# Rescheduling the last gate-weight transposes of group 0 and the second-layernorm scale of the last token group

A Trainium2 kernel in raw Bass, reviewed for correctness before it was run.

## The reference

~~~python
import numpy as np
import jax
import jax.numpy as jnp
def _softmax(x, axis=-1):
    return jax.nn.softmax(x, axis=axis)
def _gelu(x):
    return jax.nn.gelu(x, approximate=True)
def _silu(x):
    return jax.nn.silu(x)
def _sigmoid(x):
    return jax.nn.sigmoid(x)
def _layernorm(x, axis=-1, eps=1e-05):
    m = jnp.mean(x, axis=axis, keepdims=True)
    v = jnp.var(x, axis=axis, keepdims=True)
    return (x - m) / jnp.sqrt(v + eps)
def _scatter_add(tgt, idx, src, axis=0):
    return tgt.at[idx].add(src)
def _segment_sum(src, seg, n):
    return jax.ops.segment_sum(src, seg, n)
kernel_name = 'mk_xattn_ffn_d1_seqx_r2_62bb82'
def setup_inputs(seed: int=0):
    np.random.seed(seed)
    _w = jnp.asarray
    def _rec_inputs():
        import jax
        import jax.numpy as jnp
        _rk = jax.random.key(seed)
        x = 7.22e-05 + 1 * jax.random.normal(jax.random.fold_in(_rk, 1), (2, 2048, 512), jnp.float32)
        _lenS = 2048 - jax.random.randint(jax.random.fold_in(_rk, 7), (2,), 0, max(1, 2048 // 4) + 1, jnp.int32)
        _lenS2 = 128 - jax.random.randint(jax.random.fold_in(_rk, 8), (2,), 0, max(1, 128 // 4) + 1, jnp.int32)
        _ctx_1024P = jax.random.normal(jax.random.fold_in(_rk, 11), (2, 16, 512), jnp.float32)
        _ctx_1024c = jax.random.dirichlet(jax.random.fold_in(_rk, 511), 0.3 * jnp.ones((16,), jnp.float32), (2, 128))
        _ctx_1024t = jnp.einsum('bsk,bkd->bsd', _ctx_1024c, _ctx_1024P)
        _ctx_1024t = _ctx_1024t * jax.lax.rsqrt(jnp.mean(jnp.square(_ctx_1024t)) + 1e-12) * 0.953939
        ctx_1024 = 4.13588e-05 + 0.999923 * (_ctx_1024t + 0.3 * jax.random.normal(jax.random.fold_in(_rk, 611), (2, 128, 512), jnp.float32))
        return (x, ctx_1024)
    x, ctx_1024 = _rec_inputs()
    def _L0_xattn_setup():
        import jax, jax.numpy as jnp
        import numpy as np
        EMBED_DIM = 512
        B, QL, KL = (4, 1024, 1024)
        key = jax.random.key(seed)
        k1, k2, k3, k4 = jax.random.split(key, 4)
        hidden_states = jax.random.normal(k1, (B, QL, EMBED_DIM), dtype=jnp.float32)
        decoder_hidden_states = jax.random.normal(k2, (B, KL, EMBED_DIM), dtype=jnp.float32)
        Wq = jax.random.normal(k3, (EMBED_DIM, EMBED_DIM), dtype=jnp.float32) * (1.0 / np.sqrt(EMBED_DIM))
        Wkv = jax.random.normal(k4, (EMBED_DIM, 2 * EMBED_DIM), dtype=jnp.float32) * (1.0 / np.sqrt(EMBED_DIM))
        return {'hidden_states': hidden_states, 'decoder_hidden_states': decoder_hidden_states, 'Wq': Wq, 'Wkv': Wkv}
    _L0_xattn_all = _L0_xattn_setup()
    _L0_xattn_in = {k: v for k, v in _L0_xattn_all.items() if k in ('Wq', 'Wkv')}
    del _L0_xattn_all
    def _L0_ffn_setup():
        import jax, jax.numpy as jnp
        import numpy as np
        BLOCK = 32
        W_BITS = 4
        ACT_BITS = 16
        def act_qdq(x):
            qmax = 2.0 ** (ACT_BITS - 1) - 1.0
            scale = jnp.maximum(jnp.max(jnp.abs(x)) / qmax, 1e-12)
            return jnp.clip(jnp.round(x / scale), -qmax - 1.0, qmax) * scale
        def fixed_qdq_u16(x):
            scale = 1.0 / 65536.0
            return jnp.clip(jnp.round(x / scale), 0.0, 65535.0) * scale
        def lpbq_dequant(w):
            O, I = w.shape
            qmax = 2.0 ** (W_BITS - 1) - 1.0
            wb = w.reshape(O, I // BLOCK, BLOCK)
            s = jnp.maximum(jnp.max(jnp.abs(wb), axis=-1, keepdims=True) / qmax, 1e-12)
            wq = jnp.clip(jnp.round(wb / s), -qmax - 1.0, qmax) * s
            return wq.reshape(O, I)
        key = jax.random.key(seed)
        k1, k2, k3, k4 = jax.random.split(key, 4)
        B, S, H, I = (2, 2048, 512, 1536)
        x = jax.random.normal(k1, (B, S, H), jnp.float32)
        w_gate = jax.random.normal(k2, (I, H), jnp.float32) * 0.02
        w_up = jax.random.normal(k3, (I, H), jnp.float32) * 0.02
        w_down = jax.random.normal(k4, (H, I), jnp.float32) * 0.02
        return {'x': x, 'w_gate': w_gate, 'w_up': w_up, 'w_down': w_down}
    _L0_ffn_all = _L0_ffn_setup()
    _L0_ffn_in = {k: v for k, v in _L0_ffn_all.items() if k in ('w_gate', 'w_up', 'w_down')}
    del _L0_ffn_all
    return {'x': x, 'ctx_1024': ctx_1024, 'L0_xattn_Wq': _L0_xattn_in['Wq'], 'L0_xattn_Wkv': _L0_xattn_in['Wkv'], 'L0_ffn_w_gate': _L0_ffn_in['w_gate'], 'L0_ffn_w_up': _L0_ffn_in['w_up'], 'L0_ffn_w_down': _L0_ffn_in['w_down']}
def reference(x, ctx_1024, L0_xattn_Wq, L0_xattn_Wkv, L0_ffn_w_gate, L0_ffn_w_up, L0_ffn_w_down):
    import jax
    import jax.numpy as jnp
    def _L0_xattn_ref(hidden_states, decoder_hidden_states, Wq, Wkv):
        import jax, jax.numpy as jnp
        import numpy as np
        EMBED_DIM = 512
        B, QL, KL = (4, 1024, 1024)
        d = Wq.shape[0]
        scale = 1.0 / np.sqrt(d)
        query = hidden_states @ Wq
        kv = decoder_hidden_states @ Wkv
        key, value = jnp.split(kv, 2, axis=-1)
        scores = jnp.einsum('bqd,bkd->bqk', query, key) * scale
        w = jax.nn.softmax(scores, axis=-1)
        return jnp.einsum('bqk,bkd->bqd', w, value)
    def _L0_ffn_ref(x, w_gate, w_up, w_down):
        import jax, jax.numpy as jnp
        import numpy as np
        BLOCK = 32
        W_BITS = 4
        ACT_BITS = 16
        def act_qdq(x):
            qmax = 2.0 ** (ACT_BITS - 1) - 1.0
            scale = jnp.maximum(jnp.max(jnp.abs(x)) / qmax, 1e-12)
            return jnp.clip(jnp.round(x / scale), -qmax - 1.0, qmax) * scale
        def fixed_qdq_u16(x):
            scale = 1.0 / 65536.0
            return jnp.clip(jnp.round(x / scale), 0.0, 65535.0) * scale
        def lpbq_dequant(w):
            O, I = w.shape
            qmax = 2.0 ** (W_BITS - 1) - 1.0
            wb = w.reshape(O, I // BLOCK, BLOCK)
            s = jnp.maximum(jnp.max(jnp.abs(wb), axis=-1, keepdims=True) / qmax, 1e-12)
            wq = jnp.clip(jnp.round(wb / s), -qmax - 1.0, qmax) * s
            return wq.reshape(O, I)
        x = act_qdq(x)
        up = act_qdq(x @ lpbq_dequant(w_up).T)
        gate = act_qdq(x @ lpbq_dequant(w_gate).T)
        sig = fixed_qdq_u16(jax.nn.sigmoid(gate))
        gate = act_qdq(gate * sig)
        o = act_qdq(gate * up)
        return o @ lpbq_dequant(w_down).T
    x = x + _L0_xattn_ref(_layernorm(x, axis=-1), ctx_1024, L0_xattn_Wq, L0_xattn_Wkv)
    x = x + _L0_ffn_ref(_layernorm(x, axis=-1), L0_ffn_w_gate, L0_ffn_w_up, L0_ffn_w_down)
    return x
_drawn_inputs = setup_inputs
def setup_inputs(seed=0):
    import zlib
    import numpy as np
    out = dict(_drawn_inputs(seed))
    spreads = {}
    factors = {}
    for name, (base, spread) in spreads.items():
        noise = np.random.default_rng([zlib.crc32(name.encode()), seed]).standard_normal(out[name].shape)
        drawn = base * np.exp(spread * noise) if base else spread * noise
        out[name] = jnp.asarray(drawn.astype(out[name].dtype))
    for name, factor in factors.items():
        out[name] = (out[name] * factor).astype(out[name].dtype)
    return out
~~~

## The kernel before

This version passed the check below.

Parts that the change does not touch are left out, as marked.

~~~python
from contextlib import ExitStack
import concourse.bass as bass
from concourse import mybir
P = 128
B, S, D = 2, 2048, 512
KV = 128
I = 1536
T = B * S
EPS = 1e-5
QMAX = 32767.0
TINY = 1e-12
BLK = 32
NG = T // 512
TI = 4
KC = D // P
OC = I // P
UPG = OC // 2
NU = NG * UPG
GPB = NG // B
UW = 1024
NBLK = OC * D // BLK
SCALE = float(D) ** -0.5
ROUND = 12582912.0
PV_LAG = TI + 3
X2_LAG = PV_LAG + 1
H_LAG = X2_LAG + TI + 3
W_SLOT = NG * TI + PV_LAG
W_BANK = (0, 1, 2, 3, 4, 5, 6, 2, 3, 4, 5, 6)
W_ORDER = (2, 3, 0, 1, 7, 8, 4, 5, 6, 9, 10, 11)
W_EARLY = 2
W_LAST = 9
LATE = (0, 2, 3, 1)
LATE_AT = {NG * TI + X2_LAG - 3: LATE[:1], NG * TI + X2_LAG - 1: LATE[1:2], NG * TI + X2_LAG: LATE[2:]}
PAIR_AT = {NG * TI + X2_LAG + 1: 21, NG * TI + X2_LAG + 2: 23, NG * TI + X2_LAG + 5: 25, NG * TI + X2_LAG + 6: 27}
def low_count(c):
    return W_ORDER.index(c) + 1
WTOP = 2048.0
H_ODD = TI * (NG // 2)
H_EVEN = TI * (NG // 2 - 1)
KEPT = 23
SHELF = (8, 9, 10, 11, 12, 13, 14, 22, 23, 2, 3, 4, 5, 6, 7, 1, 15, 16, 17, 18, 19, 20, 21)
BENCH = (0, 1, 2, 3, 0, 1, 2, 3, 4, 5, 0, 1, 2, 3, 4, 5, 6, 7, 0, 1, 2, 3, 4, 5, 8)
PARKED = 16
BACK = (9, 6, 7, 0, 1, 2, 3, 4, 5, 8, 10, 11, 9, 6, 7, 0)
TURN = tuple(range(10)) + tuple(range(39, 48)) + tuple(range(10, 39))
A_UNITS = 32
B_UNIT = 33
STAY = 42
HOLD = (1, 2, 3, 4, 5, 8, 0, 6, 7, 9, 10, 11, 12, 13, 14, 15)
N_LD = 8
# ... lines 51 to 54 left out
HALF = {tile_of(TURN[q]): half_of(q) for q in range(NU)}
WHOLE = (3, 4, 5, 6)
SPLIT = (7, 0, 1, 2)
NS = len(SPLIT) * UPG
LATE_SIGNS = 22
EARLY = (1, 3, 5, 7, 9, 11, 12, 13)
LOADS = EARLY + tuple(range(14, NU))
D1_SCALE = 2.0 ** -15
RING = 4
FAR = 40
POOL_HI = (9, 11, 15, 17, 21)
# ... lines 66 to 87 left out
SLOT, AFTER, PART, PART_AFTER, FREED = plan_bench()
# ... lines 89 to 93 left out
ALU = mybir.AluOpType
ACT = mybir.ActivationFunctionType
AX = mybir.AxisListType
RMAX = bass.bass_isa.ReduceOp.max
def need(eng, sem, value):
    if isinstance(value, int) and value <= 0:
        return
    eng.wait_ge(sem, value)
def build(nc, x, ctx_in, wq_in, wkv_in, wg_in, wu_in, wd_in, out):
    x_v = x.rearrange("b (p j i) d -> b j p (i d)", p=P, j=GPB, i=TI)
    out_v = out.rearrange("b (p j i) d -> b j p (i d)", p=P, j=GPB, i=TI)
    gate_d = nc.dram_tensor("gate_park", [NU, P, UW], F32).ap()
    up_d = nc.dram_tensor("up_park", [NU, P, UW], F32).ap()
    x2_d = nc.dram_tensor("x2_park", [NG, P, TI * D], F32).ap()
    wd_d = nc.dram_tensor("wdown_park", [P, 12288], F16).ap()
    sign_d = nc.dram_tensor("sign_park", [NU, P, UW], I16).ap()
    prod_d = nc.dram_tensor("product_park", [PARKED, P, UW], F32).ap()
    d1_d = nc.dram_tensor("first_park", [len(SPLIT), 2, P, UW], F32).ap()
    with ExitStack() as stack:
        def sem(name):
            return stack.enter_context(nc.semaphore(name))
        big = stack.enter_context(nc.sbuf_tensor("big", [P, 51200], F32))
        small = stack.enter_context(nc.sbuf_tensor("small", [P, 1840], F32))
        ps = stack.enter_context(nc.psum_tensor("ps", [P, 8, 512], F32))
# ... lines 118 to 121 left out
        X = part(0, 16384).rearrange("p (g i d) -> p g i d", g=NG, i=TI)
        XT = part(0, 16384).bitcast(F16).rearrange("p (g l k t) -> p g l k t", g=NG, l=2, k=KC)
        HT0 = 16384
        H = part(HT0, 16384).rearrange("p (g i d) -> p g i d", g=NG, i=TI)
        ctx_sb = part(HT0 + 4096, 1024).rearrange("p (b d) -> p b d", b=B)
        ctxT = part(HT0 + 5120, 1024).rearrange("p (k b s) -> p k b s", k=KC, b=B)
        KT = part(HT0 + 6144, 1024).rearrange("p (k s) -> p k s", k=KC)
# ... lines 129 to 131 left out
        gate_out = part(HT0, 2048).rearrange("p (s w) -> p s w", s=2)
        wd_prep = part(HT0 + 2048, 6144).bitcast(F16).rearrange("p (l c n) -> p l c n", l=2, c=OC)
        W_NAT = part(HT0 + 8 * UW, 6144).bitcast(F16).rearrange("p (l w) -> p l w", l=2)
        def natural(l, m, c):
# ... lines 136 to 138 left out
        WG = part(32768, 6144).bitcast(F16).rearrange("p (l k o) -> p l k o", l=2, k=KC)
        WN = part(38912, 6144)
        U0 = 45056
        WU = part(U0, 6144).bitcast(F16).rearrange("p (l k o) -> p l k o", l=2, k=KC)
        WD_FIRST = cut(0, 1024).bitcast(F16).rearrange("p (l c n) -> p l c n", l=2, c=2)
        WD = part(U0, 6144).bitcast(F16).rearrange("p (l c n) -> p l c n", l=2, c=OC)
        M = part(U0, 1024).rearrange("p (k b s) -> p k b s", k=KC, b=B)
        V = part(U0 + 1024, 1024).rearrange("p (b d) -> p b d", b=B)
# ... lines 147 to 153 left out
        Q = part(HT0, 24576).bitcast(I16).rearrange("p (h w) -> p h w", h=NU)
# ... lines 155 to 196 left out
        bn = cut(0, 192).rearrange("p (n s) -> p n s", n=32)
        ve = cut(256, 32)
        rs1 = cut(288, 32)
        nmax = cut(320, 32)
# ... lines 201 to 204 left out
        ssq = cut(224, 32)
        rs2 = cut(448, 32)
        ve1 = cut(1504, 32)
        smax = cut(480, 32)
        mv = cut(1800, 16).rearrange("p (n s) -> p n s", n=8)
        wmean = cut(1816, 4)
        half = cut(512, 32)
        bmax = cut(544, 192)
        binv = cut(736, 192)
# ... lines 214 to 237 left out
        pt_mm, pt_ev, av_mm, x2_d_s = sem("pt_mm"), sem("pt_ev"), sem("av_mm"), sem("x2_done")
        bn1_d, mv1_d, negm_d, ssq_d, ve2_d, rs2_d, h2_d = (sem(n) for n in
                                                           ("bn1_d", "mv1_d", "negm_d", "ssq_d", "ve2_d", "rs2_d", "h2_d"))
        ht_mm, ht_ev, hcol_d, x2_st = sem("ht_mm"), sem("ht_ev"), sem("hcol_d"), sem("x2_st")
        w_blk, w_inv, w_rnd, w_deq = sem("w_blk"), sem("w_inv"), sem("w_rnd"), sem("w_deq")
# ... lines 243 to 247 left out
        xinv_d, hq_d, hhi_d, hlo_d = sem("xinv_d"), sem("hq_d"), sem("hhi_d"), sem("hlo_d")
        g_mm, g_ev, g_mx = sem("g_mm"), sem("g_ev"), sem("g_mx")
        g_st = [sem("g_st0"), sem("g_st1")]
        u_mm, u_ev, u_mx = sem("u_mm"), sem("u_ev"), sem("u_mx")
# ... lines 252 to 307 left out
                high_given(eng, c // 2)
        def d1_stored(eng, m):
            eng.wait_ge(d1_st, 16 * m + 16)
        @block.sync
        def _(sp):
            sp.dma_start(ctx_sb, ctx_in.rearrange("b s d -> s b d")).then_inc(ctx_ld, 16)
            sp.dma_start(wq, wq_in.rearrange("(k p) n -> p k n", p=P)).then_inc(wq_ld, 16)
            sp.dma_start(wkv[:, :, 0:D], wkv_in.rearrange("(k p) n -> p k n", p=P)[:, :, 0:D]).then_inc(wk_ld, 16)
            sp.dma_start(wkv[:, :, D:2 * D], wkv_in.rearrange("(k p) n -> p k n", p=P)[:, :, D:2 * D]).then_inc(wv_ld, 16)
            for g in range(NG):
                sp.dma_start(X[:, g].rearrange("p i d -> p (i d)"), x_v[g // GPB, g % GPB]).then_inc(x_ld[g], 16)
                if 1 <= g < 3:
                    g = g - 1
                    c = slice(g * OC // 2, (g + 1) * OC // 2)
                    sp.dma_start(WN.rearrange("p (c d) -> p c d", c=OC)[:, c],
                                 wg_in.rearrange("(c p) d -> p c d", p=P)[:, c]).then_inc(wg_ld[g], 16)
            with nc.sync.Fori(0, NG) as g:
                sp.wait_ge(x2_d_s, TI * g + TI)
                sp.dma_start(x2_d[g], X[:, g].rearrange("p i d -> p (i d)")).then_inc(x2_st, 16)
            def turn_up_weights(l, k):
                sp.dma_start(WU[:, l, k].rearrange("p (c o) -> p c o", c=OC), W_NAT[:, l, k * I:(k + 1) * I],
                             transpose=True).then_inc(wu_turned, 16)
            def turn_down_weights(l, h):
                sp.dma_start(wd_prep[:, l, :, h * P:(h + 1) * P], W_NAT[:, l, h * I:(h + 1) * I],
                             transpose=True).then_inc(wd_turned, 16)
            def turn_half(u):
                g = u // 2 + 1
                turned = hx[:, g % 2].rearrange("p (k i t) -> p k i t", k=KC, i=TI)
                if u % 2 == 0:
                    sp.wait_ge(hq_d, KC + g)
                    need(sp, hlo_d, KC + g - 2 if g > 2 else 0)
                for i in range(u % 2 * 2, u % 2 * 2 + 2):
                    sp.dma_start(turned[:, :, i], hq[:, g % 2, i * D:(i + 1) * D],
                                 transpose=True).then_inc((wd_turned, wu_turned)[g % 2], 16)
            def park_gate(g):
                for n in range(UPG):
                    if g == 0 and n == 3:
                        sp.wait_ge(wt_lo, OC)
                        sp.dma_start(WN.rearrange("p (c d) -> p c d", c=OC),
                                     wu_in.rearrange("(c p) d -> p c d", p=P)).then_inc(wn_ld[1], 16)
                    if g == 4 and n >= 2:
                        turn_up_weights(0, n - 2)
                        turn_up_weights(1, n - 2)
                    if g == 6 and 2 <= n:
                        sp.wait_ge(wt_lo, 2 * OC + 3 * n - 3)
                        turn_down_weights(0, n - 2)
                        turn_down_weights(1, n - 2)
                    sp.wait_ge(g_ev, g * UPG + n + 1)
                    sp.dma_start(gate_d[g * UPG + n], gate_out[:, n % 2]).then_inc(g_st[n % 2], 16)
                    sp.wait_ge(sign_ev, g * UPG + n + 1)
                    sp.dma_start(sign_d[g * UPG + n], (sign_early if g < 3 else sign_late)[:, n % 2]).then_inc(sign_st[n % 2], 16)
                    if g * UPG + n < 2 * (NG - 1):
                        turn_half(g * UPG + n)
            for g in range(4):
                park_gate(g)
            sp.wait_ge(wt_lo, 2 * OC)
            sp.dma_start(WN.rearrange("p (h n) -> p h n", h=KC),
                         wd_in.rearrange("(h p) n -> p h n", p=P)).then_inc(wn_ld[2], 16)
            for g in range(4, NG - 1):
                park_gate(g)
            sp.wait_ge(wd_turned, 16 * (2 * KC + H_EVEN))
            sp.dma_start(wd_d, wd_prep.rearrange("p l c n -> p (l c n)")).then_inc(wd_st, 16)
            def fetch_gate(i):
                need(sp, g_ld[(i - 6) % N_LD], 16 * ((i - 6) // N_LD))
                sp.dma_start(place(i), gate_d[tile_of(i)]).then_inc(g_ld[(i - 6) % N_LD], 16)
            def park_sign(n):
                sp.wait_ge(sign_ev, n + 1)
                sp.dma_start(sign_d[n], sign_late[:, n % 2]).then_inc(sign_st[n % 2], 16)
            for s in range(2):
                sp.wait_ge(g_st[s], 16 * STAY // 2)
            for i in range(6, 9):
                fetch_gate(i)
            for n in range(STAY, STAY + 3):
# ... lines 381 to 452 left out
            for n in range(B_UNIT, NU):
# ... lines 454 to 465 left out
                if n == B_UNIT + 8:
                    sp.wait_ge(bact_d, NU // 2)
                    sp.wait_ge(bdve_d, NU // 2)
                    sp.dma_start(WD_FIRST, wd_d.rearrange("p (l c n) -> p l c n", l=2, c=OC)[:, :, 0:2]).then_inc(wd_ld[0], 16)
                    for c in EARLY[:3]:
                        fetch_up_c(c)
                park_up(n)
            sp.wait_ge(u_mm, NU + 1)
            wd_v = wd_d.rearrange("p (l c n) -> p l c n", l=2, c=OC)
            sp.wait_ge(wd_ld[0], 16)
            for n, r in enumerate((1, 2, 3, 4, 5, 0)):
# ... lines 477 to 565 left out
                store_out(NG - 2, r)
            g = SPLIT[-1]
            for i in range(TI):
                r, w = i // 2, slice(i % 2 * 512, i % 2 * 512 + 512)
                sp.wait_ge(fin_d, 2 * (NG - 1) + i + 1)
                sp.dma_start(out_v[g // GPB, g % GPB, :, i * 512:i * 512 + 512], x2_home(NG - 1, r)[:, w]).then_inc(out_st[r], 16)
            for r in range(2):
                sp.wait_ge(out_st[r], 16 * (NG + 1))
        @block.gpsimd
        def _(pool):
            pool.wait_ge(consts, 5)
            def rstd1(g):
                r = rs1[:, TI * g:TI * g + TI]
                pool.wait_ge(ve1_d, g + 1)
                nc.gpsimd.tensor_tensor(r, ve1[:, TI * g:TI * g + TI], half[:, TI * g:TI * g + TI],
                                        ALU.pow).then_inc(rs1_d, 1)
                pool.wait_ge(rs1_d, 2 * g + 1)
                nc.gpsimd.tensor_scalar(r, r, SCALE, 1.0, ALU.mult, ALU.mult).then_inc(rs1_d, 1)
            for g in range(2):
                rstd1(g)
            def all_max(k, src, dst):
                pool.wait_ge(col_max, k + 1)
                nc.gpsimd.partition_all_reduce(col[dst], col[src], P, RMAX).then_inc(col_all, 1)
            def quant_weights(at, blocks, base):
                w = WN[:, bass.ds(at * blocks * BLK, blocks * BLK)]
                wb = w.rearrange("p (n e) -> p n e", e=BLK)
                inv = binv[:, bass.ds(at * blocks, blocks)].unsqueeze(2).to_broadcast([P, blocks, BLK])
                scl = bscl[:, bass.ds(at * blocks, blocks)].unsqueeze(2).to_broadcast([P, blocks, BLK])
                nc.gpsimd.tensor_tensor(wb, wb, inv, ALU.mult).then_inc(w_inv, 1)
                pool.wait_ge(w_inv, base + at + 1)
                nc.gpsimd.tensor_scalar(w, w, ROUND, 1.0, ALU.add, ALU.mult).then_inc(w_rnd, 1)
                pool.wait_ge(w_rnd, 2 * base + 2 * at + 1)
                nc.gpsimd.tensor_scalar(w, w, -ROUND, 1.0, ALU.add, ALU.mult).then_inc(w_rnd, 1)
                pool.wait_ge(w_rnd, 2 * base + 2 * at + 2)
                nc.gpsimd.tensor_tensor(wb, wb, scl, ALU.mult).then_inc(w_deq, 1)
            def normalise(g):
                for r in (g, g + 1) if g + 2 == NG else (g,):
                    c = bass.ds(TI * r, TI)
                    pool.wait_ge(ve2_d, r + 1)
                    nc.gpsimd.tensor_tensor(rs2[:, c], ve[:, c], half[:, c], ALU.pow).then_inc(rs2_d, 1)
                pool.wait_ge(rs2_d, g + 1)
                for i in range(TI):
                    nc.gpsimd.tensor_scalar(H[:, g, i], X[:, g, i], negm[:, bass.ds(TI * g + i, 1)],
                                            rs2[:, bass.ds(TI * g + i, 1)], ALU.add, ALU.mult).then_inc(h2_d, 1)
            all_max(0, "wmx0", "wall0")
            pool.wait_ge(w_blk, 1)
            quant_weights(0, NBLK // 8, 0)
            rstd1(2)
            for at in (1, 2):
                quant_weights(at, NBLK // 8, 0)
            rstd1(3)
            for g in range(NG - 1):
                normalise(g)
                if g < 4:
                    rstd1(g + 4)
                if g < 4:
                    quant_weights(g + 3, NBLK // 8, 0)
            quant_weights(7, NBLK // 8, 0)
            all_max(2, "wmx1", "wall1")
            pool.wait_ge(w_blk, 2)
            for at in range(8):
                quant_weights(at, NBLK // 8, 8)
            all_max(3, "wmx2", "wall2")
            pool.wait_ge(w_blk, 3)
            for at in range(8):
                quant_weights(at, NBLK // 8, 16)
            all_max(4, "gmx", "gall")
            all_max(5, "smx", "sall")
            all_max(6, "umx", "uall")
            for t in POOL_HI:
                product_given(pool, t)
                if t in PART_AFTER:
                    slot_free(pool, PART_AFTER[t])
                nc.gpsimd.tensor_scalar(halves[:, PART[t]], seat(2 * t), D1_SCALE, 1.0, ALU.mult, ALU.mult).then_inc(pool_ph, 1)
            all_max(7, "omx", "oall")
        @block.tensor
        def _(pe):
            def turn(dst, src):
                return nc.tensor.transpose(dst, src, ident)
            pe.wait_ge(consts, 5)
            pe.wait_ge(ctx_ld, 16)
            for b in range(B):
                for k in range(KC):
                    mm = turn(ps[:, b, k * P:(k + 1) * P], ctx_sb[:, b, k * P:(k + 1) * P])
                mm.then_inc(pro_mm, 1)
            pe.wait_ge(wq_ld, 16)
            for k in range(KC):
                for m in range(KC):
# ... lines 654 to 682 left out
            NT = NG * TI
# ... lines 684 to 711 left out
            def turn_h(n):
# ... lines 713 to 716 left out
                mm.then_inc(ht_mm, 1)
            def turn_weights(c):
                bank = W_BANK[c]
                pe.wait_ge(w_deq, (2 * c + 4) // 3)
                if bank == 4 and c < 5:
                    pe.wait_ge(pt_ev, NG)
                if bank > 4 and c < 7:
                    pe.wait_ge(x2_d_s, NT + bank - 6)
                if bank in W_BANK[:c]:
                    pe.wait_ge(wt_lo, low_count(W_BANK.index(bank)))
                for k in range(KC):
                    mm = turn(ps[:, bank, k * P:(k + 1) * P], WN[:, c * D + k * P:c * D + (k + 1) * P])
                mm.then_inc(wt_mm, 1)
            turn_x(0)
            pe.wait_ge(pro_ev, 12)
            for n in range(W_SLOT + W_LAST):
                if n + 1 < NT:
                    turn_x(n + 1)
                if n % TI == 2 and TI <= n < NT + TI:
                    turn_p(n // TI - 1)
                if n < NT:
                    scores(n)
                if PV_LAG <= n < NT + PV_LAG:
                    attend(n - PV_LAG)
                if W_SLOT <= n < W_SLOT + W_LAST:
                    if n == W_SLOT:
                        pe.wait_ge(xt_ev, NT)
                        pe.wait_ge(exp_d, NT)
                    turn_weights(n - W_SLOT)
                if H_LAG <= n < TI + H_LAG:
                    turn_h(n - H_LAG)
            def keep_warm(count, square, width, bank):
                for _ in range(count):
                    nc.tensor.matmul(ps[0:width, bank, 0:width], square, square, start=True, stop=True)
            keep_warm(4, ident, P, 7)
            pe.wait_ge(col_max, 2)
            nc.tensor.transpose(ps[0:1, 7, 0:P], col["hmx"], ident).then_inc(ht_mm, 1)
            pe.wait_ge(ht_ev, TI + 1)
            nc.tensor.transpose(col["hall"], h_row, ident[0:1, 0:1]).then_inc(col_all, 1)
            def unit(w, g, n, done):
                for j in range(2):
                    o = (2 * n + j) * P
                    for k in range(KC):
                        if done is g_mm and isinstance(g, int) and g + n + j == 0:
                            pe.wait_ge(hlo_d, k + 1)
                        for a, b in ((0, 0), (1, 0), (0, 1)):
                            mm = nc.tensor.matmul(ps[:, 2 * (n % 2) + j], w[:, a, k, o:o + P], XT[:, g, b, k],
                                                  start=(k == 0 and a + b == 0), stop=(k == KC - 1 and b == 1))
                mm.then_inc(done, 1)
            def product(w, g, mm_sem, ev_sem):
                for n in range(UPG):
                    need(pe, ev_sem, g * UPG + n - 1)
                    if isinstance(g, int) and g == 0 and ev_sem is g_ev:
                        pe.wait_ge(wt_lo, (low_count(1), low_count(8), low_count(8), low_count(8), low_count(9), OC)[n])
                    unit(w, g, n, mm_sem)
                    if isinstance(g, int) and g == 0 and ev_sem is g_ev and n < OC - W_LAST:
                        turn_weights(W_LAST + n)
            def gate(g):
                if not (isinstance(g, int) and g == 0):
                    pe.wait_ge(hlo_d, g + KC)
                product(WG, g, g_mm, g_ev)
            gate(0)
            with nc.tensor.Fori(1, NG) as g:
                gate(g)
            pe.wait_ge(wu_turned, 16 * (2 * KC + H_ODD))
            def raise_unit(g, n, last=False):
                b = 2 * ((n + 2) % 4)
                for j in range(2):
                    if last and j:
                        mm.then_inc(u_mm, 1)
                    o = (2 * (n % UPG) + j) * P
                    for k in range(KC):
                        for a, c in ((0, 0), (1, 0), (0, 1)):
                            mm = nc.tensor.matmul(ps[:, b + j], WU[:, a, k, o:o + P], XT[:, g, c, k],
                                                  start=(k == 0 and a + c == 0), stop=(k == KC - 1 and c == 1))
                mm.then_inc(u_mm, 1)
            for n in range(2 * UPG):
                if 2 <= n < 4:
                    pe.wait_ge(g_ev, NU - 4 + n + 1)
                need(pe, u_ev, n - 3)
                raise_unit(n // UPG, n)
            with nc.tensor.Fori(1, NG // 2 - 1) as t:
                for n in range(2 * UPG):
                    pe.wait_ge(u_ev, 2 * UPG * t + n - 3)
                    raise_unit(2 * t + n // UPG, n)
            for n in range(NU - 2 * UPG, NU):
                pe.wait_ge(u_ev, n - 3)
                raise_unit(n // UPG, n, n + 1 == NU)
            def first_pass(j):
                b0 = 4 * (j % 2)
                need(pe, d1_ev, 2 * j - 2)
                for n in range(UPG):
                    t = UPG * j + n
# ... lines 810 to 893 left out
        def _(act):
# ... lines 895 to 913 left out
            NT = NG * TI
# ... lines 915 to 938 left out
            def scale_late(n):
                act.wait_ge(rs2_d, NG)
                act.wait_ge(late_d, TI)
                act.wait_ge(hcol_d, NT // 2 + 2)
                nc.scalar.activation(H[:, NG - 1, n % TI], H[:, NG - 1, n % TI], ACT.Copy,
                                     scale=rs2[:, n:n + 1]).then_inc(late_d, 1)
            def take_hT(n):
                act.wait_ge(ht_mm, n + 1)
                t = n * P
                copy(first_h[:, :, t:t + P], ps[:, 7].rearrange("p (k t) -> p k t", k=KC)).then_inc(ht_ev, 1)
            def weights_hi(c, bank):
                act.wait_ge(wt_mm, c + 1)
                copy(WG[:, 0, :, c * P:(c + 1) * P], ps[:, bank].rearrange("p (k o) -> p k o", k=KC)).then_inc(wt_hi, 1)
# ... lines 952 to 959 left out
            take_xT(0)
            for n in range(W_SLOT + W_LAST + 1):
                if n + 1 < NT:
                    take_xT(n + 1)
# ... lines 964 to 968 left out
                if X2_LAG < n <= NT + X2_LAG:
                    spread(n - X2_LAG - 1)
                    for i in LATE_AT.get(n, ()):
                        centre(NT - TI + i)
                if W_SLOT < n <= W_SLOT + W_LAST:
                    weights_hi(n - W_SLOT - 1, W_BANK[n - W_SLOT - 1])
                if n % TI == 0 and TI <= n < NT + TI:
                    for i in (0, 1):
# ... lines 977 to 984 left out
                if g == 2:
                    act.wait_ge(hlo_d, KC)
                if g > 2:
                    h_turned(act, g - 2)
                if g + 1 == NG:
                    act.wait_ge(late_d, 2 * TI)
                nc.scalar.activation(hq[:, g % 2], H[:, g].rearrange("p i d -> p (i d)"), ACT.Copy,
                                     scale=col["xinv"]).then_inc(hq_d, 1)
            h_int(1)
            for n in range(NT - TI, NT):
                scale_late(n)
            def take_gate(g, turned=None):
                for n in range(UPG):
                    kept = isinstance(g, int) and g * UPG + n >= STAY
                    dst = shelf[:, SHELF[n]] if kept else gate_out[:, n % 2]
                    act.wait_ge(g_mm, g * UPG + n + 1)
                    if not kept:
                        need(act, g_mx, g * UPG + n - 1)
                    elif n == 0:
                        act.wait_ge(wd_turned, 16 * (2 * KC + H_EVEN))
                    if not kept and not (isinstance(g, int) and g == 0 and n < 2):
                        act.wait_ge(g_st[n % 2], 16 * (g * (UPG // 2) + n // 2))
                    copy(dst, ps[:, 2 * (n % 2):2 * (n % 2) + 2].rearrange("p b w -> p (b w)")).then_inc(g_ev, 1)
                    u = g * UPG + n if isinstance(g, int) else NU
                    if u % 2 and u < 2 * NG - 3:
                        h_int((u + 3) // 2)
                    if turned is not None:
                        for c in (range(2 * n, 2 * n + 2) if turned == 1 else range(3 * n, min(3 * n + 3, OC))):
                            natural_hi(turned, c)
                    act.wait_ge(g_ev, g * UPG + n + 1)
                    if not (isinstance(g, int) and g == 0 and n < 2):
                        act.wait_ge(sign_st[n % 2], 16 * (g * (UPG // 2) + n // 2))
                    early = u < 3 * UPG
                    if u < 2 or u == 3 * UPG:
                        act.wait_ge(hq_d, KC + 1 if early else KC + NG - 1)
                    nc.scalar.activation((sign_early if early else sign_late)[:, n % 2], dst, ACT.Sign).then_inc(sign_ev, 1)
                    if u < OC - W_LAST:
                        weights_hi(W_LAST + u, W_BANK[W_LAST + u])
            take_gate(0)
            for g in range(1, 3):
                take_gate(g)
            take_gate(3, 1)
            with nc.scalar.Fori(4, 6) as g:
                take_gate(g)
            take_gate(6, 2)
            take_gate(7)
            def take_up(n):
                b = 2 * ((n + 2) % 4)
                if n + 1 == NU:
                    act.wait_ge(u_mx, NU + 1)
                act.wait_ge(u_mm, NU + 1 if n + 1 == NU else n + 1)
                if n < STAY:
                    need(act, u_mx, n - 1)
                    need(act, u_st[n % 2], 8 * (n - n % 2))
                else:
                    q = TURN.index(KEPT + BACK.index(HOLD[n - STAY]))
                    act.wait_ge((bact_d, bdve_d)[q % 2], q // 2 + 1)
                copy(up_place(n), ps[:, b:b + 2].rearrange("p b w -> p (b w)")).then_inc(u_ev, 1)
            def gate_ready(i):
                if i >= 6:
                    act.wait_ge(g_ld[(i - 6) % N_LD], 16 * ((i - 6) // N_LD) + 16)
            def gate_int(i):
                gate_ready(i)
                need(act, sig_d, i - 1)
                nc.scalar.activation(g_int[:, i % 2], place(i), ACT.Copy, scale=col["ginv"]).then_inc(qact_d, 1)
            def gate_abs(i):
                gate_ready(i)
                need(act, a_mx, i - 1)
                nc.scalar.activation(g_abs[:, i % 2], place(i), ACT.Abs, scale=col["ginv"]).then_inc(abs_d, 1)
            def sigmoid(i):
                if i % 3 == 0:
                    act.wait_ge(qact_d, i // 3 + 1)
                else:
                    act.wait_ge(qdve_d, 2 * (i // 3) + i % 3)
# ... lines 1059 to 1162 left out
        def _(dve):
# ... lines 1164 to 1177 left out
            for q in range(4):
                r = slice(32 * q, 32 * q + 32)
                nc.vector.tensor_copy(ident[r, r], same[r]).then_inc(consts, 1)
            nc.vector.memset(half, -0.5).then_inc(consts, 1)
            linked(nc.vector.memset(scol, 0.0))
            linked(nc.vector.memset(ocol, 0.0))
# ... lines 1184 to 1202 left out
            NT = NG * TI
# ... lines 1204 to 1236 left out
            def var2(g):
                c = slice(TI * g, TI * g + TI)
                dve.wait_ge(ssq_d, TI * g + TI)
                nc.vector.tensor_scalar(ve[:, c], ssq[:, c], 1.0 / D, EPS, ALU.mult, ALU.add).then_inc(ve2_d, 1)
            def h_max(n):
                lone = n + TI >= NT
# ... lines 1243 to 1249 left out
                nc.vector.tensor_reduce(hcol[:, j:j + 1], H[:, n // TI, i if lone else i - 1:i + 1], AX.XY, ALU.max,
                                        apply_absolute_value=True).then_inc(hcol_d, 1)
            def weights_lo(c):
                dve.wait_ge(wt_hi, c + 1)
                hi, lo = (WG[:, l, :, c * P:(c + 1) * P] for l in range(2))
                nc.vector.tensor_tensor(lo, ps[:, W_BANK[c]].rearrange("p (k o) -> p k o", k=KC), hi,
                                        ALU.subtract).then_inc(wt_lo, 1)
            def natural_lo(m, c):
                dve.wait_ge(wt_hi, m * OC + c + 1)
                if m == 2 and c == 0:
                    dve.wait_ge(wu_turned, 16 * (2 * KC + H_ODD))
# ... lines 1261 to 1273 left out
            for n in range(NT + H_LAG + 2):
# ... lines 1275 to 1290 left out
                if W_SLOT + 4 <= n < W_SLOT + 4 + W_EARLY:
                    weights_lo(W_ORDER[n - W_SLOT - 4])
                for i in LATE_AT.get(n - 1, ()):
                    h_max(NT - TI + i)
# ... lines 1295 to 1301 left out
                linked(nc.vector.reciprocal(col[rec], col[scale]))
                return nc.vector.tensor_scalar(col[inv], col[rec], factor, None, ALU.mult)
            dve.wait_ge(hcol_d, NT // 2 + 2)
            dve.wait_ge(rs2_d, NG)
            linked(nc.vector.tensor_tensor(hcol[:, NT // 2 - 2:], hcol[:, NT // 2 - 2:], rs2[:, NT - TI:], ALU.mult))
            nc.vector.tensor_reduce(col["hmx"], hcol, AX.X, ALU.max).then_inc(col_max, 1)
            dve.wait_ge(ht_mm, TI + 1)
            linked(nc.vector.tensor_reduce(col["fin"][0:1], ps[0:1, 7, 0:P], AX.X, ALU.max))
            nc.vector.tensor_copy(h_row, col["fin"][0:1].to_broadcast([1, P])).then_inc(ht_ev, 1)
            for c in W_ORDER[W_EARLY:W_EARLY + 2]:
                weights_lo(c)
            dve.wait_ge(col_all, 2)
            quant_scale("xs", "xinv", "gt", "grc", "hall", 1.0).then_inc(xinv_d, 1)
            dve.wait_ge(x2_st, 16 * NG)
            for k in range(KC):
                src, hi, lo = hq[:, 0, k * 512:(k + 1) * 512], XT[:, 0, 0, k], XT[:, 0, 1, k]
                dve.wait_ge(hq_d, k + 1)
                nc.vector.tensor_copy(hi, src).then_inc(hhi_d, 1)
                dve.wait_ge(hhi_d, k + 1)
                nc.vector.tensor_tensor(lo, src, hi, ALU.subtract).then_inc(hlo_d, 1)
            for c in W_ORDER[W_EARLY + 2:W_LAST]:
                weights_lo(c)
            def split_h(g):
                hi, lo = (XT[:, g, l].rearrange("p k t -> p (k t)") for l in range(2))
                h_turned(dve, g)
                nc.vector.tensor_copy(hi, hx[:, g % 2]).then_inc(hhi_d, 1)
                dve.wait_ge(hhi_d, g + KC)
                nc.vector.tensor_tensor(lo, hx[:, g % 2], hi, ALU.subtract).then_inc(hlo_d, 1)
            scalar2(col["fg"], col["xs"], col["pw0"], 1.0)
            def gate_max(g, turned=None, units=range(UPG)):
                for n in units:
                    dve.wait_ge(g_ev, g * UPG + n + 1)
                    kept = isinstance(g, int) and g * UPG + n >= STAY
                    nc.vector.tensor_reduce(gcol[:, bass.ds(g * UPG + n, 1)], shelf[:, SHELF[n]] if kept else gate_out[:, n % 2],
                                            AX.X, ALU.max, apply_absolute_value=True).then_inc(g_mx, 1)
                    u = g * UPG + n if isinstance(g, int) else NU
                    if u < OC - W_LAST:
                        weights_lo(W_LAST + u)
                    if u % 2 and 3 <= u < 2 * NG:
                        split_h(u // 2)
                    if turned is not None:
                        for c in (range(2 * n, 2 * n + 2) if turned == 1 else range(3 * n, min(3 * n + 3, OC))):
                            natural_lo(turned, c)
            gate_max(0)
            gate_max(1, units=range(2))
            linked(block_max(0, 1, wn_ld[1]))
            block_scales(1)
            common_scale(1, 2)
            gate_max(1, units=range(2, UPG))
            gate_max(2)
            gate_max(3, 1)
            gate_max(4, units=range(2))
            linked(block_max(0, 1, wn_ld[2]))
            block_scales(2)
            common_scale(2, 3)
            gate_max(4, units=range(2, UPG))
            gate_max(5)
            gate_max(6, 2)
            gate_max(7)
            dve.wait_ge(g_mx, NU)
            nc.vector.tensor_reduce(col["gmx"], gcol, AX.X, ALU.max).then_inc(col_max, 1)
            dve.wait_ge(col_all, 5)
            quant_scale("gsc", "ginv", "gt", "grc", "gall", col["fg"]).then_inc(ginv_d, 1)
            scalar2(col["fu"], col["xs"], col["pw1"], 1.0)
            def up_max(n):
                if n + 1 == NU:
                    for j in range(2):
                        dve.wait_ge(u_mm, NU + j)
                        nc.vector.tensor_reduce(ucol[:, (NU, 0)[j]:(NU, 0)[j] + 1], ps[:, 2 * ((n + 2) % 4) + j], AX.X, ALU.max,
                                                apply_absolute_value=True).then_inc(u_mx, 1)
                    return
                dve.wait_ge(u_ev, n + 1)
                nc.vector.tensor_reduce(ucol[:, n + 1:n + 2], up_place(n), AX.X, ALU.max,
                                        apply_absolute_value=True).then_inc(u_mx, 1)
# ... lines 1376 to 1558 left out
_INS = ['x', 'ctx_1024', 'L0_xattn_Wq', 'L0_xattn_Wkv', 'L0_ffn_w_gate', 'L0_ffn_w_up', 'L0_ffn_w_down']
_OUTS = [((B, S, D), 'float32')]
def kernel(**inputs):
# ... lines 1562 to 1567 left out
    for name in _INS:
        a = _np.ascontiguousarray(inputs[name])
        arrays[f"in_{name}_dram"] = a
        args.append(nc.dram_tensor(f"in_{name}_dram", a.shape, _mybir.dt.from_np(a.dtype), kind="ExternalInput").ap())
    for i, (shape, dtype) in enumerate(_OUTS):
        dt = _mybir.dt.from_np(_np.dtype(dtype))
        args.append(nc.dram_tensor(f"out_{i}_dram", shape, dt, kind="ExternalOutput").ap())
# ... lines 1575 to 1579 left out
~~~

## The change

The last three gate-weight chunks (9, 10, 11) are transposed one gate unit later. The tensor engine issues them after units 1 to 3 of group 0 instead of units 0 to 2, and ScalarE and VectorE take their high and low halves one unit later to match. The reload of `WN` with the up weights moves from unit 3 to unit 4 of group 0. On GpSimd, the reciprocal standard deviation of the last group is no longer computed ahead of group 6's normalisation, so group 6 need not wait for the last group's variance.

~~~diff
--- before.py
+++ after.py
@@ -340,9 +340,9 @@
                     sp.dma_start(turned[:, :, i], hq[:, g % 2, i * D:(i + 1) * D],
                                  transpose=True).then_inc((wd_turned, wu_turned)[g % 2], 16)
             def park_gate(g):
                 for n in range(UPG):
-                    if g == 0 and n == 3:
+                    if g == 0 and n == 4:
                         sp.wait_ge(wt_lo, OC)
                         sp.dma_start(WN.rearrange("p (c d) -> p c d", c=OC),
                                      wu_in.rearrange("(c p) d -> p c d", p=P)).then_inc(wn_ld[1], 16)
                     if g == 4 and n >= 2:
@@ -598,12 +598,13 @@
                 nc.gpsimd.tensor_scalar(w, w, -ROUND, 1.0, ALU.add, ALU.mult).then_inc(w_rnd, 1)
                 pool.wait_ge(w_rnd, 2 * base + 2 * at + 2)
                 nc.gpsimd.tensor_tensor(wb, wb, scl, ALU.mult).then_inc(w_deq, 1)
             def normalise(g):
-                for r in (g, g + 1) if g + 2 == NG else (g,):
-                    c = bass.ds(TI * r, TI)
-                    pool.wait_ge(ve2_d, r + 1)
-                    nc.gpsimd.tensor_tensor(rs2[:, c], ve[:, c], half[:, c], ALU.pow).then_inc(rs2_d, 1)
+                c = bass.ds(TI * g, TI)
+                pool.wait_ge(ve2_d, g + 1)
+                nc.gpsimd.tensor_tensor(rs2[:, c], ve[:, c], half[:, c], ALU.pow).then_inc(rs2_d, 1)
+                if g + 1 == NG:
+                    return
                 pool.wait_ge(rs2_d, g + 1)
                 for i in range(TI):
                     nc.gpsimd.tensor_scalar(H[:, g, i], X[:, g, i], negm[:, bass.ds(TI * g + i, 1)],
                                             rs2[:, bass.ds(TI * g + i, 1)], ALU.add, ALU.mult).then_inc(h2_d, 1)
@@ -613,9 +614,9 @@
             rstd1(2)
             for at in (1, 2):
                 quant_weights(at, NBLK // 8, 0)
             rstd1(3)
-            for g in range(NG - 1):
+            for g in range(NG):
                 normalise(g)
                 if g < 4:
                     rstd1(g + 4)
                 if g < 4:
@@ -768,10 +769,10 @@
                     need(pe, ev_sem, g * UPG + n - 1)
                     if isinstance(g, int) and g == 0 and ev_sem is g_ev:
                         pe.wait_ge(wt_lo, (low_count(1), low_count(8), low_count(8), low_count(8), low_count(9), OC)[n])
                     unit(w, g, n, mm_sem)
-                    if isinstance(g, int) and g == 0 and ev_sem is g_ev and n < OC - W_LAST:
-                        turn_weights(W_LAST + n)
+                    if isinstance(g, int) and g == 0 and ev_sem is g_ev and 1 <= n <= OC - W_LAST:
+                        turn_weights(W_LAST + n - 1)
             def gate(g):
                 if not (isinstance(g, int) and g == 0):
                     pe.wait_ge(hlo_d, g + KC)
                 product(WG, g, g_mm, g_ev)
@@ -1017,10 +1018,10 @@
                     early = u < 3 * UPG
                     if u < 2 or u == 3 * UPG:
                         act.wait_ge(hq_d, KC + 1 if early else KC + NG - 1)
                     nc.scalar.activation((sign_early if early else sign_late)[:, n % 2], dst, ACT.Sign).then_inc(sign_ev, 1)
-                    if u < OC - W_LAST:
-                        weights_hi(W_LAST + u, W_BANK[W_LAST + u])
+                    if 1 <= u <= OC - W_LAST:
+                        weights_hi(W_LAST + u - 1, W_BANK[W_LAST + u - 1])
             take_gate(0)
             for g in range(1, 3):
                 take_gate(g)
             take_gate(3, 1)
@@ -1334,10 +1335,10 @@
                     kept = isinstance(g, int) and g * UPG + n >= STAY
                     nc.vector.tensor_reduce(gcol[:, bass.ds(g * UPG + n, 1)], shelf[:, SHELF[n]] if kept else gate_out[:, n % 2],
                                             AX.X, ALU.max, apply_absolute_value=True).then_inc(g_mx, 1)
                     u = g * UPG + n if isinstance(g, int) else NU
-                    if u < OC - W_LAST:
-                        weights_lo(W_LAST + u)
+                    if 1 <= u <= OC - W_LAST:
+                        weights_lo(W_LAST + u - 1)
                     if u % 2 and 3 <= u < 2 * NG:
                         split_h(u // 2)
                     if turned is not None:
                         for c in (range(2 * n, 2 * n + 2) if turned == 1 else range(3 * n, min(3 * n + 3, OC))):
~~~

## The check

The check is the build for the chip, then a run in the instruction-level simulator with its race detector on. The run must end, and the outputs must be finite and agree with the reference within bounds. The ways it can end:

A. it passes
B. a data race: two accesses to the same memory (SBUF, PSUM or DRAM) that nothing orders, a PSUM bank conflict among them
C. a semaphore race: a wait that different increments can meet, or an increment or clear that is not ordered with a wait and can change what the wait sees
D. deadlock or hang: instructions wait on each other for ever, whether the build finds the cycle, the simulator stops, or the run times out
E. NaN or inf turns up in an output or on the way
F. wrong values: finite, but they differ from the reference by more than the check allows
G. a read of memory that was never written or still holds another tile's data, or an access out of bounds
H. the build refuses the kernel: no space, an operand or instruction that the hardware rules do not allow, or a check of the builder such as low-precision accumulation
I. the chip stops the program with an error

## The review, before the run

**GpSimd.** `normalise(g)` now does one pow per group and returns early for group 7. `rs2_d` still reaches 8. Group 6 waits `rs2_d >= 7`, and `scale_late` and the final DVE maximum still wait `rs2_d >= NG`. Group 6 no longer waits `ve2_d >= 8`. Its inputs are ordered by `ve2_d >= 7`, as for earlier groups. Safe in the lines shown.

**`WN` reload.** SP waits `wt_lo >= OC` at n == 4. The twelfth low half is now written after `gate_max` unit 3. That needs `g_ev` 4, and copy 3 on ScalarE needs `g_st[1] >= 16` (unit 1's store) and `g_mx >= 2`. `h_int(3)` on ScalarE precedes `weights_hi(11)` and needs only `turn_half(0)` and `turn_half(1)`. SP issues all of these before n == 4, so there is no cycle. The last reader of `WN`, `turn_weights(11)`, precedes `wt_hi` 12 and `wt_lo` 12.

**Counts.** PE, ACT and DVE all shift by one: `W_LAST + n - 1` and `W_LAST + u - 1` for 1..3 give 9, 10, 11. `wt_mm`, `wt_hi` and `wt_lo` reach 12 with the gate weights. Unit 4 waits `wt_lo >= 10` and unit 5 waits 12; DVE supplies these after units 1 and 3. No deadlock.

**PSUM.** Chunks 9, 10, 11 use banks 4, 5, 6. Their waits are `low_count(4)`=7, `low_count(5)`=8 and `low_count(6)`=9, so each bank's earlier reader has finished. Gate units use banks 0 to 3. Unit 0 waits 4 (chunks 0, 1) and unit 1 waits 6 (chunks 7, 8 in banks 2, 3). Safe.

**Low halves in `WG`: the least trustworthy place.** Unit n multiplies chunks 2n and 2n+1 and reads both halves, because `unit` runs `(1, 0)` with `w[:, 1, k, o:o+P]`. DVE writes the low halves in `W_ORDER = (2,3,0,1,7,8,4,5,6,9,10,11)`. The `wt_lo` values needed are:

- unit 0: 4
- unit 1: 2
- unit 2 (chunks 4, 5): 8
- unit 3 (chunks 6, 7): 9
- unit 4: 10
- unit 5: 12

The explicit tuple is `(low_count(1), low_count(8), low_count(8), low_count(8), low_count(9), OC)`, which is 4, 6, 6, 6, 10, 12. It is short for units 2 and 3.

In the old code, the bank-reuse waits inside `turn_weights` filled the gap. `turn_weights(10)` waited 8 just before unit 2, and `turn_weights(11)` waited 9 just before unit 3. Now only `turn_weights(9)` (7) precedes unit 2, and only `turn_weights(10)` (8) precedes unit 3. The strongest wait is one short in both places:

- Unit 2, j = 1 reads `WG[:, 1, :, 640:768]`, written by `weights_lo(5)`, which raises `wt_lo` to 8. PE knows only 7.
- Unit 3, j = 0 reads chunk 6's low half (`wt_lo` 9). PE knows only 8.

Other paths do not close this:

- Unit 2's `g_ev >= 1` and unit 3's `g_ev >= 2` come from ScalarE copies that wait on `g_mm`. `need(act, g_mx, n-1)` is empty for n = 0, 1. Only copy 2 waits on `g_mx` 1, and that first protects unit 4.
- `hlo_d >= 4` is signalled before DVE starts `weights_lo(7), (8), (4), (5), (6)`.
- `w_deq` comes from GpSimd, which waits on nothing after those writes.

The high halves are covered, since `weights_lo(8)` already waited `wt_hi >= 9`.

By timing, the values would probably be right. Units 0 and 1 take 48 matmuls of 512 columns, about 10 µs at the rate on the Trainium skill's "TensorE: Matmul & The Clock Gate" page, and five short DVE subtractions should end sooner. However, the Trainium skill's architecture overview says engines synchronise only through semaphores, and no semaphore orders this SBUF write before its read. The race detector should report it.

Chances: A 6, B 88, C 1, D 2, E 0, F 1, G 2, H 0, I 0.

Forecast: B

## The result

The version failed with a data race.

~~~text
RaceCondition: Single-core race (core 0)
READ(big) without proper synchronization with prior op WRITE(big) which is DVE instruction #241, but this READ is only synchronized with DVE instructions through #240.
Prior Instruction I-6987 : DVE TensorTensor wait:S[wt_hi]>=6 out=[dt.float16@big_set+72320:[[102400, 128], [1536, 4], [1, 128]]] in=[dt.float32@ps_set+2560:[[4096, 128], [1, 512]], dt.float16@big_set+66176:[[102400, 128], [1536, 4], [1, 128]]] op=AluOpType.subtract  update:S[wt_lo]++1
Current Instruction I-2145 :  PE Matmult out=[dt.float32@ps_set+512:[[4096, 128], [1, 512]]] in=[dt.float16@big_set:[[102400, 128], [1, 512]], dt.float16@big_set+72320:[[102400, 128], [1, 128]]] start_tensor_calc=False stop_tensor_calc=False tile_size=(128, 128) tile_position=(0, 0) 
  F
~~~

## The repair

A later version passed the same check. Against the failing version:

~~~diff
--- before.py
+++ after.py
@@ -762,19 +762,19 @@
                             pe.wait_ge(hlo_d, k + 1)
                         for a, b in ((0, 0), (1, 0), (0, 1)):
                             mm = nc.tensor.matmul(ps[:, 2 * (n % 2) + j], w[:, a, k, o:o + P], XT[:, g, b, k],
                                                   start=(k == 0 and a + b == 0), stop=(k == KC - 1 and b == 1))
                 mm.then_inc(done, 1)
             def product(w, g, mm_sem, ev_sem):
                 for n in range(UPG):
                     need(pe, ev_sem, g * UPG + n - 1)
                     if isinstance(g, int) and g == 0 and ev_sem is g_ev:
-                        pe.wait_ge(wt_lo, (low_count(1), low_count(8), low_count(8), low_count(8), low_count(9), OC)[n])
+                        pe.wait_ge(wt_lo, (low_count(1), low_count(8), low_count(5), low_count(6), low_count(9), OC)[n])
                     unit(w, g, n, mm_sem)
                     if isinstance(g, int) and g == 0 and ev_sem is g_ev and 1 <= n <= OC - W_LAST:
                         turn_weights(W_LAST + n - 1)
             def gate(g):
                 if not (isinstance(g, int) and g == 0):
                     pe.wait_ge(hlo_d, g + KC)
                 product(WG, g, g_mm, g_ev)
             gate(0)
             with nc.tensor.Fori(1, NG) as g:
~~~

## Why

The fault is on the tensor engine. In group 0 of the gate product, unit n reads weight chunks 2n and 2n+1 from `WG`, both halves, because `unit` runs `((0, 0), (1, 0), (0, 1))` over `w[:, a, k, o:o + P]`. DVE writes the low halves in the order `W_ORDER = (2, 3, 0, 1, 7, 8, 4, 5, 6, 9, 10, 11)` and raises `wt_lo` by one each time. Chunk 5 is the eighth and chunk 6 the ninth. So unit 2 needs `wt_lo` at 8 and unit 3 needs it at 9.

The explicit wait is `(low_count(1), low_count(8), low_count(8), low_count(8), low_count(9), OC)[n]`, which is 4, 6, 6, 6, 10, 12. It is too low for units 2 and 3, in both versions. What made the earlier version safe was another wait, the bank-reuse line in `turn_weights`: `pe.wait_ge(wt_lo, low_count(W_BANK.index(bank)))`. Chunks 9, 10 and 11 reuse banks 4, 5 and 6, so that line waits for 7, 8 and 9.

- Before the change, `turn_weights(10)` ran after unit 1 and its wait for 8 covered unit 2. `turn_weights(11)` ran after unit 2 and its wait for 9 covered unit 3.
- After `1 <= n <= OC - W_LAST` with `turn_weights(W_LAST + n - 1)`, only `turn_weights(9)`, waiting for 7, precedes unit 2. Only `turn_weights(10)`, waiting for 8, precedes unit 3.

The message matches this number for number. `WG` begins at fp16 element 65536 and its low plane at 71680. The DVE write at 72320 is therefore low-plane column 640, which is chunk 5. Its wait `S[wt_hi]>=6` and its PSUM operand at 2560, bank 5, agree. The matmul reads 128 columns at 72320 and writes PSUM at 512, bank 1. That is unit 2 with j = 1, k = 0 and the pair (1, 0). "Only synchronized with DVE instructions through #240" is `weights_lo(4)`, the seventh increment, one short of the write at #241.

The repair changes only the tuple. Entry 2 becomes `low_count(5)` = 8 and entry 3 becomes `low_count(6)` = 9. Each unit now waits at least for the last low half that it reads. For unit 3, chunk 7 was fifth and is covered by 9. This is a cure, since the read is now ordered after the write by a semaphore. It adds no cycle: DVE issues `weights_lo` for `W_ORDER[W_EARLY + 2:W_LAST]` before `gate_max(0)`, so 8 and 9 do not depend on unit 2 or 3. The later transposes keep the shifted schedule, and that version passed.

The other edits have no part in the fault: the GpSimd `normalise` change and the `WN` reload at n == 4. The ACT and DVE shifts follow the PE shift and stand in the passing version too.

The run reported only the chunk 5 read. The same gap at unit 3, chunk 6, follows from the arithmetic. No run of a version with only entry 2 corrected is shown.

## On a chip

The missing order is real on a chip: the architecture overview of the Trainium skill says that engines run in parallel and synchronise only through semaphores, so a late DVE subtraction would let the matmul take old bytes as chunk 5's low half and give wrong gate values without an error. Whether it would happen often is not shown; between its wait for six low halves, which stands before unit 1, and the read, PE runs unit 1, the transposes of chunk 9 (which wait for seven) and the j = 0 half of unit 2, and DVE may well have finished by then.

## The review in hindsight

The forecast was right, and the review named the exact access that the tool reported: unit 2, j = 1, chunk 5's low half, with PE knowing 7 where 8 is needed. The deciding step was listing the `wt_lo` value each unit needs beside the explicit tuple, then asking which other wait had been filling the gap. It found that wait in the bank-reuse line of `turn_weights` and saw that the shift moved it one unit later. It also closed the indirect paths through `g_ev`, `g_mx`, `hlo_d` and `w_deq` before concluding.

One statement rests on little: that "five short DVE subtractions should end sooner" than units 0 and 1. No duration for them is worked out, and no run shows it. The review did not let that estimate decide the forecast.

## What to carry to other kernels

When a call is moved within one engine's stream, list every wait inside it and ask which later instructions relied on those waits, even when the wait was written for another purpose. Here a wait for reuse of a PSUM bank was also the only thing ordering a read of SBUF weights. Where a producer writes in a permuted order, compute for each consumer the largest position among all the pieces it reads, and compare that with the wait on its own line. A consumer that states its own full need does not lose that order when its neighbours in the same stream move, as long as the producer's order of increments stays the same.
